# A change to a kernel

A Trainium2 kernel in raw Bass. Each change is traced through the code before it is run; then its result is given, and at the end why.

## The inputs

From the reference program:

~~~python
kernel_name = 'mk_macaron_d1_jaxref_r4_be4fd2'
~~~

The reference program's inputs, by name, type and shape:

~~~text
L0_attn_x: float32 [2, 4096, 256]
L0_attn_Wq: float32 [256, 256]
L0_attn_Wk: float32 [256, 256]
L0_attn_Wv: float32 [256, 256]
L0_attn_Wb: float32 [256, 4]
L0_attn_conv_q_w: float32 [256, 1, 4]
L0_attn_conv_k_w: float32 [256, 1, 4]
L0_attn_conv_v_w: float32 [256, 1, 4]
L0_attn_rms_w: float32 [64]
L0_attn_Wo: float32 [256, 256]
L0_ffn_gate_w: float32 [256, 8]
L0_ffn_w1: float32 [8, 256, 128]
L0_ffn_w2: float32 [8, 128, 256]
L0_ffn_w3: float32 [8, 256, 128]
~~~

## The kernel

This version passes the check below. Parts that the changes do not touch are left out, as marked.

~~~python
from contextlib import ExitStack
import concourse.bass as bass
from concourse import mybir
P = 128
B, L, DM = 2, 4096, 256
NT = B * L // P
KC = DM // P
E, HF = 8, 128
TPB = 4
TB = TPB * P
H, D, KW = 4, 64, 4
PR = H // 2
NB = NT // TPB
GB = 8
NG = NT // GB
NTP = NT + E
NTL = 2 * NTP
# ... lines 18 to 24 stand in the diff
F32R = mybir.dt.float32r
I32 = mybir.dt.int32
# ... lines 27 to 29 left out
def wait(eng, sem, value):
    if not (isinstance(value, int) and value <= 0):
        eng.wait_ge(sem, value)
def pass_by(eng, passed):
    eng.sem_inc(passed, 1)
# ... lines 35 to 42 left out
class Kept:
    def __init__(self, ctx, nc):
        def sb(n, shape, dt=F32):
            return ctx.enter_context(nc.sbuf_tensor(n, shape, dt))
# ... lines 47 to 53 left out
        self.ends = sb("ends", [P, 2, E])
    def semaphore(self, n):
# ... lines 56 to 61 left out
class Fresh:
    def __init__(self, wq, wk, wv, wb, cq, ck, cv, rms_w, wo, gate_w, w1, w2, w3):
# ... lines 64 to 70 stand in the diff
            return ctx.enter_context(nc.sbuf_tensor(f"{name}_{n}", shape, dt))
        def sem(n):
            return kept.semaphore(f"{name}_{n}")
        def sems(n, k):
            return [sem(f"{n}{j}") for j in range(k)]
        ident = kept.ident
# ... lines 77 to 80 left out
        before = sb("before", [P, P])
        ones = sb("ones", [P, P])
        rank = sb("rank", [P, E])
        zero = sb("zero", [P, ROW])
        first_row = sb("first_row", [P, 2, E])
        tile_no = sb("tile_no", [P, 2, NTP])
        tile_row = sb("tile_row", [P, 2, NTP])
# ... lines 88 to 90 left out
        tab = sb("tab", [P, 2, NTL], I32)
        xb = sb("xb", [P, 4, GB, ROW])
        stats = sb("stats", [P, GB, 6])
        mv = sb("mv", [P, 4, GB, 2])
        var_eps = sb("var_eps", [P, GB])
        rstd = sb("rstd", [P, 4, GB])
        xn = sb("xn", [P, 3, GB, DM])
# ... lines 98 to 117 left out
        slot = sb("slot", [P, 2, GB])
# ... lines 119 to 121 left out
        ntile = sb("ntile", [P, 2, 2 * E])
        end1 = sb("end1", [P, 2, 2 * E])
        end2 = sb("end2", [P, 2, 2 * E])
        end4 = sb("end4", [P, 2, 2 * E])
        skip = sb("skip", [P, 2, E - 1])
        past, skipped = (xT[:].rearrange("p h c t -> p (h c t)")[:, n * NTL * (E - 1):(n + 1) * NTL * (E - 1)]
                         .rearrange("p (r t e) -> p r t e", r=2, e=E - 1) for n in range(2))
        rows = sb("rows", [P, 2, NTP])
        expert = sb("expert", [P, 2, NTP])
# ... lines 131 to 136 stand in the diff
        to = sb("to", [P, 8, TPB], I32)
        sil = xn[:, 0, 0:2].rearrange("p j d -> p (j d)").rearrange("p (j h) -> p j h", j=TPB)
        hid = xn[:, 0, 2:6].rearrange("p j d -> p (j d)").rearrange("p (k j h) -> p k j h", k=2, j=TPB)
        hhi = sb("hhi", [P, 2, TB], F32R)
        hlo = sb("hlo", [P, 2, TB], F32R)
        if first_stage:
            astage = flat[:, 6 * TPB * DM:8 * TPB * DM].rearrange("p (j c d) -> p j c d", j=4, c=KC)
# ... lines 144 to 152 left out
        yb = pt("yb", [P, TPB, DM])
# ... lines 154 to 156 left out
        x_loaded = sems("x_loaded", 4)
        consts, cleared, id_set = sem("consts"), sem("cleared"), sem("id_set")
        g_loaded, w_loaded, w_hi, w_lo = (sem(n) for n in ("g_loaded", "w_loaded", "w_hi", "w_lo"))
        stats_part, stats_ready, rstd_part, rstd_ready, xn_ready = (sem(n) for n in (
            "stats_part", "stats_ready", "rstd_part", "rstd_ready", "xn_ready"))
        xT_done, xT_ready, lg_done, lg_read = (sem(n) for n in ("xT_done", "xT_ready", "lg_done", "lg_read"))
        pick, mask_ready, exp_ready, pos_done = (sem(n) for n in ("pick", "mask_ready", "exp_ready", "pos_done"))
        scl_part, scl_ready, row_part, row_made = (sem(n) for n in ("scl_part", "scl_ready", "row_part", "row_made"))
# ... lines 165 to 187 stand in the diff
        def table_row(k, which, engine, most):
            _, got = nc.values_load_multi_w_load_instructions(
                tab[0:1, which, TPB * k:TPB * (k + 1)], engines=[engine], min_val=0, max_val=most,
                skip_runtime_bounds_check_because="the table holds sums of at most seven ones, and rows of the lists")
            return got
        @block.sync
        def _(sp):
            def load_x(m):
# ... lines 196 to 204 stand in the diff
                sp.dma_start(bstage[:], fresh.wb.rearrange("(c p) n -> p c n", p=P)).then_inc(attn_loaded, 16)
                for j, w in enumerate((fresh.ck, fresh.cv, fresh.cq)):
                    sp.dma_start(kept.taps[:, j], w.rearrange("(r p) o k -> p r (o k)", p=P)).then_inc(attn_loaded, 16)
                for h in range(2):
                    sp.dma_start(rms2[h * D:(h + 1) * D, :], fresh.rms_w.rearrange("(d o) -> d o", o=1))\
                      .then_inc(attn_loaded, 16)
            if first_stage:
                load_x(0)
                sp.dma_start(gws[:], fresh.gate_w.rearrange("(c p) e -> p c e", p=P)).then_inc(g_loaded, 16)
                for m in range(1, 4):
                    load_x(m)
            for q in range(KC):
                for h, w in enumerate((fresh.w1, fresh.w3)):
                    sp.dma_start(stage[:, :, q, h * HF:(h + 1) * HF],
                                 w.rearrange("e (c p) h -> c p e h", p=P)[q]).then_inc(w_loaded, 16)
            sp.dma_start(stage[:, :, 2, :], fresh.w2.rearrange("e h d -> h e d")).then_inc(w_loaded, 16)
            if first_stage:
                for m in range(4, NG):
                    load_x(m)
            sp.wait_ge(tab_ready, 1)
            for r in range(2):
                _, ends = nc.values_load_multi_w_load_instructions(
                    fill[0:1, r * E:(r + 1) * E], engines=[mybir.EngineType.SP], min_val=0,
                    max_val=NROWS - (E + 1) * P,
                    skip_runtime_bounds_check_because="a list's end lies in its own part of the rows")
                for e in range(E):
                    n = 1 if e < E - 1 else 1 + E
                    sp.dma_start(xrows[bass.ds(ends[e], n * P)].rearrange("(n p) d -> p n d", p=P),
                                 zero[:].unsqueeze(1).broadcast_to([P, n, ROW])).then_inc(filled, 16)
            sp.wait_ge(filled, 16 * 2 * E)
            sp.wait_ge(tab_ready, 3)
            if first_stage:
                wait_scattered(sp)
            sp.wait_ge(w_lo, E)
            for k in range(NST):
# ... lines 240 to 245 stand in the diff
        def _(pe):
            def turn_tokens(m, h):
                if h == 0:
                    pe.wait_ge(xn_ready, m + 1)
                wait(pe, xT_ready, 2 * (m - 1) + h + 1)
                for j in range(TPB):
                    for q in range(KC):
                        last = pe.transpose(both[:, h, q, j * P:(j + 1) * P],
                                            xn[:, m % 3, TPB * h + j, q * P:(q + 1) * P], ident[:])
# ... lines 255 to 266 left out
            def positions(m):
                pe.wait_ge(consts, CONSTS)
# ... lines 269 to 300 left out
            def turn_hidden(k):
                pe.wait_ge(hid_ready, k + 1)
                if k == 0 and first_stage:
                    pe.wait_ge(lg_read, 2 * NG)
                wait(pe, hhi_ready, k)
                wait(pe, hlo_ready, k)
                for j in range(TPB):
                    last = pe.transpose(ht[:, j * P:(j + 1) * P], hid[:, k % 2, j, :], ident[:])
                last.then_inc(hT_done, 1)
# ... lines 310 to 316 stand in the diff
                                         ws[:, bass.ds(experts[j], 1), a, 2].rearrange("p o d -> p (o d)"),
                                         start=(j % 2 == 0 and t == 0), stop=(t == 2), skip_group_check=True)
                last.then_inc(down_done, 1)
            if first_stage:
# ... lines 321 to 334 left out
            pe.wait_ge(tab_ready, 3)
# ... lines 336 to 351 left out
        def _(dve):
# ... lines 353 to 415 left out
            def row_ends(m):
                factors, addends = (xb[:, m % 4, :, DM + 1 + n:DM + 5:2] for n in range(2))
                dve.tensor_copy(xb[:, m % 4, :, DM], goal[:, GB * m:GB * (m + 1)]).then_inc(row_made, 1)
                dve.wait_ge(scl_ready, m + 1)
                dve.tensor_tensor(factors, scl[:].rearrange("p r j -> p j r"),
                                  rstd[:, m % 4].unsqueeze(2).broadcast_to([P, GB, 2]), ALU.mult).then_inc(row_made, 1)
# ... lines 422 to 424 left out
            def places(m):
                n = ROWS * m
                dve.wait_ge(pos_done, m + 1)
                dve.tensor_tensor(row[:], pos[:, 0:2 * GB * E].rearrange("p (r j e) -> p r j e", r=2, e=E),
                                  nextrow[:, m % 2].unsqueeze(2).broadcast_to([P, 2, GB, E]), ALU.add).then_inc(row_part, 1)
                dve.tensor_tensor(nextrow[:, (m + 1) % 2], nextrow[:, m % 2],
                                  pos[:, 2 * GB * E:2 * (GB + 1) * E].rearrange("p (r e) -> p r e", r=2), ALU.add)\
                   .then_inc(row_part, 1)
                dve.wait_ge(row_part, n + 2)
                dve.tensor_tensor(chosen[:], choice, row[:], ALU.mult).then_inc(row_part, 1)
                dve.wait_ge(row_part, n + 3)
                dve.tensor_reduce(slot[:], chosen[:], AX.X, ALU.add).then_inc(row_part, 1)
# ... lines 437 to 442 stand in the diff
                    dve.wait_ge(row_part, ROWS * NG)
                dve.tensor_copy(fill[:], end.rearrange("p r e -> p (r e)")).then_inc(tab_ready, 1)
                dve.tensor_tensor(count[:], end, first_row[:], ALU.subtract).then_inc(table, 1)
                dve.wait_ge(table, 1)
                dve.tensor_scalar(count_i[:], count[:], P - 1.0, None, ALU.add).then_inc(table, 1)
                dve.wait_ge(table, 2)
                dve.tensor_scalar(count_i[:], count_i[:], 7, None, ALU.arith_shift_right).then_inc(table, 1)
                dve.wait_ge(table, 3)
                dve.tensor_copy(ntile[:, :, E:], count_i[:]).then_inc(table, 1)
                dve.wait_ge(table, 4)
                dve.tensor_scalar(skip[:], ntile[:, :, E:2 * E - 1], -float(P), float(REGION), ALU.mult, ALU.add)\
                   .then_inc(table, 1)
                dve.tensor_tensor(end1[:, :, E:], ntile[:, :, E:], ntile[:, :, E - 1:2 * E - 1], ALU.add).then_inc(table, 1)
                dve.wait_ge(table, 6)
                dve.tensor_tensor(end2[:, :, E:], end1[:, :, E:], end1[:, :, E - 2:2 * E - 2], ALU.add).then_inc(table, 1)
                dve.wait_ge(table, 7)
                dve.tensor_tensor(end4[:, :, E:], end2[:, :, E:], end2[:, :, E - 4:2 * E - 4], ALU.add).then_inc(table, 1)
                dve.wait_ge(table, 8)
                shape = [P, 2, NTP, E - 1]
                dve.tensor_tensor(past, tile_no[:].unsqueeze(3).broadcast_to(shape),
                                  end4[:, :, E:2 * E - 1].unsqueeze(2).broadcast_to(shape), ALU.is_ge).then_inc(table, 1)
                dve.wait_ge(table, 9)
                dve.tensor_tensor(skipped, past, skip[:].unsqueeze(2).broadcast_to(shape), ALU.mult)\
                   .then_inc(table, 1)
                dve.tensor_reduce(expert[:], past, AX.X, ALU.add).then_inc(table, 1)
                dve.wait_ge(table, 11)
                dve.tensor_reduce(rows[:], skipped, AX.X, ALU.add).then_inc(table, 1)
                dve.tensor_copy(tab[:, 0, :], expert[:].rearrange("p r t -> p (r t)")).then_inc(tab_ready, 1)
                dve.wait_ge(table, 12)
                dve.tensor_tensor(tab[:, 1, :], tile_row[:].rearrange("p r t -> p (r t)"),
                                  rows[:].rearrange("p r t -> p (r t)"), ALU.add)\
                   .then_inc(tab_ready, 1)
            def split_low(e):
                dve.wait_ge(w_hi, e + 1)
                dve.tensor_tensor(ws[:, e, 1], stage[:, e], ws[:, e, 0].bitcast(F32), ALU.subtract).then_inc(w_lo, 1)
# ... lines 478 to 484 stand in the diff
                dve.tensor_tensor(xlo[:, k % 2], tr, xhi[:, k % 2].bitcast(F32), ALU.subtract).then_inc(xlo_ready, 1)
            def hidden(k):
                dve.wait_ge(sil_ready, k + 1)
                wait(dve, hT_done, k - 1)
                dve.tensor_tensor(hid[:, k % 2], hp[:, :, HF:], sil, ALU.mult).then_inc(hid_ready, 1)
            def low_hidden(k):
# ... lines 491 to 503 stand in the diff
                    dve.tensor_scalar(astage[:, 3], astage[:, 3], rms2[:, 0:1], None, ALU.mult).then_inc(attn_scaled, 1)
                else:
                    dve.wait_ge(attn_hi, k - 10)
                    hi, lo, raw = attention_sets[k - 11]
                    dve.tensor_tensor(lo, raw, hi.bitcast(F32), ALU.subtract).then_inc(attn_lo, 1)
            if first_stage:
# ... lines 510 to 516 left out
            dve.wait_ge(cleared, 8 if first_stage else 4)
            dve.wait_ge(consts, CONSTS)
# ... lines 519 to 540 left out
            low_part(0)
            goals(1)
# ... lines 543 to 556 stand in the diff
                act.wait_ge(xT_done, 2 * m + h + 1)
                wait(act, lg_done, 2 * (m - 1) + h + 1)
                act.activation(xT[:, h], both[:, h], ACT.Copy).then_inc(xT_ready, 1)
            def exps(m):
                act.wait_ge(pick, PICK * m + 5)
# ... lines 562 to 564 left out
            def split_high(e):
                if e == 0:
                    act.wait_ge(w_loaded, 16 * 5)
                act.activation(ws[:, e, 0], stage[:, e], ACT.Copy).then_inc(w_hi, 1)
            def scaled(k):
                act.wait_ge(row_loaded[k % 5], 16 * TPB * (k // 5 + 1))
# ... lines 571 to 579 left out
            def high_part(k):
                act.wait_ge(tr_done, k + 1)
                wait(act, up_done, k - 1)
                act.activation(xhi[:, k % 2], tr, ACT.Copy).then_inc(xhi_ready, 1)
# ... lines 584 to 586 left out
                act.activation(sil, hp[:, :, 0:HF], ACT.Silu).then_inc(sil_ready, 1)
            def high_hidden(k):
# ... lines 589 to 598 stand in the diff
                hi, _, raw = attention_sets[k - 11]
                act.activation(hi, raw, ACT.Copy).then_inc(attn_hi, 1)
            if first_stage:
# ... lines 602 to 616 left out
            high_part(0)
            scaled(2)
# ... lines 619 to 626 stand in the diff
                if k + 3 < NST:
# ... lines 628 to 634 stand in the diff
                pool.wait_ge(stats_ready, m + 1)
                wait(pool, row_made, 3 * (m - 3))
                pool.tensor_scalar(var_eps[:], mv[:, m % 4, :, 1], EPS, None, ALU.add).then_inc(rstd_part, 1)
                pool.wait_ge(rstd_part, m + 2)
                pool.tensor_tensor(rstd[:, m % 4], var_eps[:], mhalf[:], ALU.pow).then_inc(rstd_ready, 1)
            def scatter(m):
                pool.wait_ge(row_part, ROWS * (m + 1))
                pool.wait_ge(row_made, 3 * (m + 1))
                for r in range(2):
                    for j in range(GB):
                        pool.indirect_dma_start(
                            out=xrows, out_offset=bass.IndirectOffsetOnAxis(ap=slots[:, m % 2, r, j:j + 1], axis=0),
                            in_=xb[:, m % 4, j, :], in_offset=None).then_inc(scattered[m % 4], 16)
                        if m == 0 and r == 0 and j == 3:
# ... lines 649 to 665 stand in the diff
                pool.wait_ge(id_set, 1)
                pool.affine_select(out=ident[:], in_=ident[:], compare_op=ALU.not_equal, fill=1.0, base=0,
                                   pattern=[[-1, P]], channel_multiplier=1).then_inc(id_set, 1)
                inverse_std(0)
                pool.memset(before[:], 1.0).then_inc(consts, 1)
                pool.wait_ge(consts, 1)
                pool.affine_select(out=before[:], in_=before[:], compare_op=ALU.is_ge, fill=0.0, base=-1,
                                   pattern=[[1, P]], channel_multiplier=-1).then_inc(consts, 1)
                pool.memset(ones[:], 1.0).then_inc(consts, 1)
                inverse_std(1)
                pool.iota(rank[:], [[-1, E]], base=E, channel_multiplier=0, allow_small_or_imprecise_dtypes=True)\
                    .then_inc(consts, 1)
                pool.iota(nextrow[:, 0].rearrange("p r e -> p (r e)"), [[REGION, 2 * E]], base=0, channel_multiplier=0,
                          allow_small_or_imprecise_dtypes=True).then_inc(consts, 1)
                pool.iota(goal[:], [[P, NT]], base=0, channel_multiplier=1,
                          allow_small_or_imprecise_dtypes=True).then_inc(consts, 1)
            pool.iota(first_row[:].rearrange("p r e -> p (r e)"), [[REGION, 2 * E]], base=0, channel_multiplier=0,
                      allow_small_or_imprecise_dtypes=True).then_inc(consts, 1)
            pool.iota(tile_no[:], [[0, 2], [1, NTP]], base=0, channel_multiplier=0, allow_small_or_imprecise_dtypes=True)\
                .then_inc(consts, 1)
            for r in range(2):
# ... lines 687 to 694 stand in the diff
                    scatter(m)
                    if m + 3 < NG:
# ... lines 697 to 703 stand in the diff
    NBK = P // SB
    BP = NBK * 2 * H
    NQ = 9
    with ctx:
        def sb(n, shape, dt=F32):
            return ctx.enter_context(nc.sbuf_tensor(f"{name}_{n}", shape, dt))
        def sem(n):
            return kept.semaphore(f"{name}_{n}")
        def sems(n, k):
            return [sem(f"{n}{j}") for j in range(k)]
        wqkv, wbs, wos, taps, ident = kept.wqkv, kept.wbs, kept.wos, kept.taps, kept.ident
        below = sb("below", [P, P])
        upto = sb("upto", [P, P])
        same16 = sb("same16", [P, P])
        same32 = sb("same32", [P, P])
# ... lines 719 to 726 stand in the diff
        rstd = sb("rstd", [P, 2])
        xn = sb("xn", [P, 2, DM])
# ... lines 729 to 774 left out
        xres = sb("xres", [P, 2, 2, DM])
        gws = sb("gws", [P, KC, E])
        colsum = sb("colsum", [P, E])
        before = sb("before", [P, P])
# ... lines 779 to 808 left out
        slot = sb("slot", [P, 2, GB])
        slots = sb("slots", [P, 2, GB], I32)
        xg = sb("xg", [P, GB, ROW])
# ... lines 812 to 814 left out
        tp = pt("tp", [P, 2, 512])
        sc = pt("sc", [P, 2, 512])
# ... lines 817 to 823 stand in the diff
             "stats_part", "stats_ready", "rstd_part", "rstd_ready", "xn_ready", "xT_done", "xhi_ready", "xlo_ready",
             "qkv_done", "beta_done", "hist_ready", "raw_ready", "tap0_ready", "conv_step", "bth_ready", "bT_done",
             "beta_ready", "silu_ready", "kx_ready", "turned", "sq_ready", "ss_ready", "ktok_ready", "kn_ready",
             "rk_ready", "cc_ready", "vtok_ready", "vn_ready"))
        gram_done, gram_read, tx_done, tx_ready, u64_done, tc_ready = (
            sems(n, 2) for n in ("gram_done", "gram_read", "tx_done", "tx_ready", "u64_done", "tc_ready"))
        blocks_out, blocks_in, solve_step, inv_out, r16_ready, tc_part = (sem(n) for n in (
            "blocks_out", "blocks_in", "solve_step", "inv_out", "r16_ready", "tc_part"))
        (n16_ready, n32_ready, x16_done, x16_ready, u16_done, r32_first, r32_ready, r32b_ready, t32_done, x32_done, i32_ready, x32_ready,
         u32_done, tu_part, tu_ready) = (sem(n) for n in (
             "n16_ready", "n32_ready", "x16_done", "x16_ready", "u16_done", "r32_first", "r32_ready", "r32b_ready", "t32_done", "x32_done",
             "i32_ready", "x32_ready", "u32_done", "tu_part", "tu_ready"))
        passed = sem("passed")
        ks_done, r_ready, mid_done, mid_ready, ds_done, s_ready = (
            sems(n, 2) for n in ("ks_done", "r_ready", "mid_done", "mid_ready", "ds_done", "s_ready"))
        osum_ready = sem("osum_ready")
        (o_done, osq_ready, oms_ready, ovar_part, og_ready, on_ready, oT_done, othi_ready, otlo_ready, y_done,
         y_read, res_loaded, stored) = (sem(n) for n in (
             "o_done", "osq_ready", "oms_ready", "ovar_part", "og_ready", "on_ready", "oT_done", "othi_ready",
             "otlo_ready", "y_done", "y_read", "res_loaded", "stored"))
        g_set, g_loaded, colsum_done, colsum_ready = (sem(n) for n in ("g_set", "g_loaded", "colsum_done", "colsum_ready"))
        (gT_done, gT_ready, glg_done, glg_read, gstats_part, gmv_ready, gvar_ready, grstd_ready, gnorm_part, gpick,
         gmask_ready, gexp_ready, gscl_part, gscl_ready, gpos_done, grow_part, grow_made, xg_loaded, gscattered) = (
            sem(n) for n in ("gT_done", "gT_ready", "glg_done", "glg_read", "gstats_part", "gmv_ready", "gvar_ready",
                             "grstd_ready", "gnorm_part", "gpick", "gmask_ready", "gexp_ready", "gscl_part",
                             "gscl_ready", "gpos_done", "grow_part", "grow_made", "xg_loaded", "gscattered"))
# ... lines 850 to 863 stand in the diff
        def steps_of(eng, body):
            def go(i, c, f, g, t, s, u, v):
# ... lines 866 to 876 left out
            for c in range(4):
                go(NS // 4 - 1, c, c < 1, c < 2, c < 3, True, True, True)
            go(NS // 4, 0, False, False, False, False, True, True)
            for c in range(1, 3):
                go(NS // 4, c, False, False, False, False, False, True)
        @block.sync
        def _(sp):
# ... lines 884 to 900 stand in the diff
                sp.dma_start(o_v[m], xres[:, par % 2]).then_inc(stored, 16)
            def load_batch(v):
                n = v[0]
                hold(stored, 64 * (n + 1))
                hold(gscattered, 16 * 2 * GB * n)
                for s in range(2):
                    sp.dma_start(xg[:, s:GB:2, 0:DM], x2_v[n, s]).then_inc(xg_loaded, 16)
# ... lines 908 to 915 left out
            def take_blocks(g):
# ... lines 917 to 919 left out
                sp.dma_start(small[:], n_dram.rearrange("b g r c -> (b g) r c")).then_inc(blocks_in, 16)
            def collect_inverses(g):
# ... lines 922 to 926 left out
                sp.dma_start(r_dram.rearrange("r b g c -> (b g) r c"), inv[:, 1]).then_inc(inv_out, 16)
                hold(r32_first, m)
                hold(r32_ready, m)
                hold(inv_out, 32 * (m + 1))
                for i in range(4):
                    sp.dma_start(r16b[32 * i + SB:32 * (i + 1), i], r_dram[:, 2 * i + 1].rearrange("r g c -> r (g c)"))\
                      .then_inc(r16_ready, 16)
                sp.dma_start(i16[:].rearrange("p i t -> p (i t)").rearrange("p (i t) -> p i t", t=SB)[:, 0:32:10],
                             i_dram[0:NBK:2].rearrange("b g r c -> (g r) b c")).then_inc(r16_ready, 16)
# ... lines 936 to 946 stand in the diff
                    take_blocks(g)
                if s:
                    store_result(s)
                if v and v[1] == 1:
# ... lines 951 to 957 stand in the diff
            hold(gscattered, 16 * 2 * NT)
        @block.tensor
        def _(pe):
            def x_turn(f):
                m = f[0]
                pe.wait_ge(xn_ready, m + 1)
# ... lines 964 to 1198 left out
            def body(f, g, t, s, u, v):
# ... lines 1200 to 1250 left out
                if t and isinstance(t[0], int) and t[0] == 0:
                    column_sums()
            steps_of(pe, body)
        @block.vector
# ... lines 1255 to 1264 stand in the diff
                    last = dve.bn_aggr(mv[:, s, :], stats[:, s, :])
                last.then_inc(stats_ready, 1)
            def norm_in(f):
                m, par, turn = f
# ... lines 1269 to 1275 stand in the diff
                m = f[0]
                dve.wait_ge(xhi_ready, m + 1)
# ... lines 1278 to 1503 left out
            def gate_row_ends(v):
# ... lines 1505 to 1509 left out
                dve.tensor_scalar(xg[:, :, DM], xg[:, :, DM], 4.0 * P, None, ALU.add).then_inc(grow_made, 1)
# ... lines 1511 to 1515 left out
            def gate_places(v):
# ... lines 1517 to 1519 left out
                wait(dve, grow_part, ROWS * n)
                dve.tensor_tensor(row[:], sc[:, 1, 2 * E:a].rearrange("p (r j e) -> p r j e", r=2, e=E),
                                  kept.ends[:].unsqueeze(2).broadcast_to([P, 2, GB, E]), ALU.add).then_inc(grow_part, 1)
                dve.wait_ge(grow_part, ROWS * n + 1)
                dve.tensor_tensor(kept.ends[:], kept.ends[:], sc[:, 1, a:b].rearrange("p (r e) -> p r e", r=2), ALU.add)\
                   .then_inc(grow_part, 1)
                dve.wait_ge(grow_part, ROWS * n + 2)
                dve.tensor_tensor(chosen[:], choice, row[:], ALU.mult).then_inc(grow_part, 1)
                dve.wait_ge(grow_part, ROWS * n + 3)
                dve.tensor_reduce(slot[:], chosen[:], AX.X, ALU.add).then_inc(grow_part, 1)
# ... lines 1530 to 1535 stand in the diff
            def clear_buffers():
                for s in range(2):
                    dve.memset(state[:, s], 0.0).then_inc(s_ready[s], 1)
                for buf in (mid, r16b, i16, i32, tu, r32b):
# ... lines 1540 to 1552 stand in the diff
            dve.wait_ge(zeroed, 1)
            def body(f, g, t, s, u, v):
                more = f and not (isinstance(f[0], int) and f[0] + 1 >= NS)
                if g:
                    if isinstance(g[0], int) and g[0] == 0:
# ... lines 1558 to 1571 left out
                    gate_sums(v)
                if u:
# ... lines 1574 to 1581 stand in the diff
                    norm_stats(after(f))
                if t:
# ... lines 1584 to 1626 left out
                if t and isinstance(t[0], int) and t[0] == 0:
                    column_sums_out()
            steps_of(dve, body)
        @block.scalar
# ... lines 1631 to 1641 stand in the diff
                wait(act, qkv_done, 3 * m)
                act.activation(xhi[:].rearrange("p c t -> p (c t)"), fr[:, 0, :], ACT.Copy).then_inc(xhi_ready, 1)
            def raw_out(f, j):
# ... lines 1645 to 1647 left out
                act.activation(raw[:, j].rearrange("p r s t -> p (r s) t")[:, :, KW - 1:],
                               fr[:, (2, 0, 1)[j], :].rearrange("p (g t) -> p g t", t=P), ACT.Copy).then_inc(raw_ready, 1)
# ... lines 1650 to 1658 left out
            def beta_tanh(f):
# ... lines 1660 to 1662 left out
                act.activation(bth[:], fr[0:H, 1, 0:2 * P], ACT.Tanh, scale=0.5).then_inc(bth_ready, 1)
# ... lines 1664 to 1758 left out
            def body(f, g, t, s, u, v):
                more = f and not (isinstance(f[0], int) and f[0] + 1 >= NS)
# ... lines 1761 to 1803 left out
        def _(pool):
# ... lines 1805 to 1809 left out
            def select(view, pattern, base, mult, op=ALU.is_ge, fill=0.0):
                link(pool.affine_select(out=view, in_=view, compare_op=op, fill=fill, base=base, pattern=pattern,
                                        channel_multiplier=mult))
# ... lines 1813 to 1868 left out
            pool.iota(kept.ends[:].rearrange("p r e -> p (r e)"), [[REGION, 2 * E]], base=0, channel_multiplier=0,
                      allow_small_or_imprecise_dtypes=True).then_inc(g_set, 1)
            pool.iota(xg[:].rearrange("p (c s) d -> p c s d", s=2)[:, :, :, DM], [[P, 4], [L, 2]], base=-4 * P,
                      channel_multiplier=1, allow_small_or_imprecise_dtypes=True).then_inc(g_set, 1)
# ... lines 1873 to 1908 left out
            def out_factor(st):
# ... lines 1910 to 1916 left out
                pool.tensor_tensor(osum[:], ovar[:], oeps[:], ALU.add).then_inc(osum_ready, 1)
# ... lines 1918 to 1921 left out
            def body(f, g, t, s, u, v):
                more = f and not (isinstance(f[0], int) and f[0] + 1 >= NS)
# ... lines 1924 to 1935 left out
                if v and v[1] != 1:
                    last = isinstance(v[0], int) and v[0] == NS // 4 - 1
                    gate_scatter(v, range(16) if last else {2: range(4), 3: range(4, 10), 0: range(10, 16)}[v[1]])
            steps_of(pool, body)
# ... lines 1940 to 1959 stand in the diff
def kernel(**inputs):
# ... lines 1961 to 1976 left out
~~~

## The check

Each version is built for the chip and then run in the instruction-level simulator with its race detector on. The run must end, and the outputs must be finite and agree with the reference within bounds. A version can fail by a data race, a semaphore race, a deadlock, NaN or inf, wrong values, a read of memory that it has not written, or a refusal by the build. The simulator fills memory that was never written with NaN and refuses most reads of bytes that still belong to an earlier tile.

## Change 1, to the kernel above

~~~diff
--- before.py
+++ after.py
@@ -18,7 +18,7 @@
 NSP = NTP // TPB
 NST = 2 * NSP
 REGION = B * L + (E + 1) * P
-ROW = DM + 5
+ROW = DM + 6
 NROWS = 2 * E * REGION
 EPS = 1e-5
 F32 = mybir.dt.float32
@@ -64,7 +64,7 @@
         self.wq, self.wk, self.wv, self.wb, self.wo, self.rms_w = wq, wk, wv, wb, wo, rms_w
         self.cq, self.ck, self.cv = cq, ck, cv
         self.gate_w, self.w1, self.w2, self.w3 = gate_w, w1, w2, w3
-def ffn(nc, name, src, xrows, sums, others_of, kept, fresh, first_stage):
+def ffn(nc, name, src, xrows, partial, sums, kept, fresh, first_stage):
     ctx = ExitStack()
     with ctx:
         def sb(n, shape, dt=F32):
@@ -131,6 +131,7 @@
         xin = raw_w[:, 0:5 * TPB * ROW].rearrange("p (k j d) -> p k j d", k=5, j=TPB)
         flat = xb[:].rearrange("p k j d -> p (k j d)")
         ys = flat[:, 0:4 * TPB * DM].rearrange("p (k j d) -> p k j d", k=4, j=TPB)
+        parts = flat[:, 6 * TPB * DM:8 * TPB * DM].rearrange("p (k j d) -> p k j d", k=2, j=TPB)
         xs = flat[:, 4 * TPB * DM:6 * TPB * DM].rearrange("p (k j d) -> p k j d", k=2, j=TPB)
         xhi = sb("xhi", [P, 2, KC, TB], F32R)
         xlo = sb("xlo", [P, 2, KC, TB], F32R)
@@ -165,23 +166,19 @@
         scattered = sems("scattered", 4)
         table, tab_ready, filled = (sem(n) for n in ("table", "tab_ready", "filled"))
         row_loaded, stored, xs_ready = sems("row_loaded", 5), sems("stored", 4), sem("xs_ready")
+        part_loaded = sems("part_loaded", 2)
         (to_ready, tr_done, xhi_ready, xlo_ready, up_done, sil_ready, hid_ready, hT_done, hhi_ready, hlo_ready,
-         down_done, y_first, y_second) = (sem(n) for n in (
+         down_done, y_ready) = (sem(n) for n in (
              "to_ready", "tr_done", "xhi_ready", "xlo_ready", "up_done", "sil_ready", "hid_ready", "hT_done",
-             "hhi_ready", "hlo_ready", "down_done", "y_first", "y_second"))
+             "hhi_ready", "hlo_ready", "down_done", "y_ready"))
         if first_stage:
             attn_loaded, attn_scaled, attn_hi, attn_lo = (sem(n) for n in (
                 "attn_loaded", "attn_scaled", "attn_hi", "attn_lo"))
-        PICK, ROWS = 11, 5
-        CONSTS = 12 if first_stage else 6
+        PICK, ROWS = 11, 6
+        CONSTS = 13 if first_stage else 7
         TERMS = [(0, 0), (0, 1), (1, 0)]
         x_v = src.rearrange("(n j p) d -> n p j d", j=GB, p=P)
         block = ctx.enter_context(nc.Block())
-        def wait_results(eng, n):
-            if n <= NSP:
-                wait(eng, y_first, n)
-            else:
-                eng.wait_ge(y_second, n - NSP)
         def wait_scattered(eng):
             for b in range(4):
                 eng.wait_ge(scattered[b], 16 * 2 * GB * (NG // 4))
@@ -196,9 +193,19 @@
                 wait(sp, scattered[m % 4], 16 * 2 * GB * (m // 4))
                 sp.dma_start(xb[:, m % 4, :, 0:DM], x_v[m]).then_inc(x_loaded[m % 4], 16)
             def load_rows(k):
-                wait_results(sp, k - 4)
+                wait(sp, y_ready, k - 4)
                 for j, r in enumerate(table_row(k, 1, mybir.EngineType.SP, NROWS - P)):
                     sp.dma_start(xin[:, k % 5, j], xrows[bass.ds(r, P)]).then_inc(row_loaded[k % 5], 16)
+            def load_parts(k):
+                if k == NSP:
+                    for b in range(4):
+                        sp.wait_ge(stored[b], 16 * TPB * ((NSP + 3 - b) // 4))
+                    if first_stage:
+                        sp.wait_ge(attn_lo, 5)
+                elif k > NSP + 1:
+                    sp.wait_ge(y_ready, k - 1)
+                for j, r in enumerate(table_row(k, 1, mybir.EngineType.SP, NROWS - P)):
+                    sp.dma_start(parts[:, k % 2, j], partial[bass.ds(r, P)]).then_inc(part_loaded[k % 2], 16)
             def load_attention_weights():
                 for j, w in enumerate((fresh.wk, fresh.wv, fresh.wq, fresh.wo)):
                     sp.dma_start(astage[:, j], w.rearrange("(c p) n -> p c n", p=P)).then_inc(attn_loaded, 16)
@@ -240,6 +247,10 @@
                 load_rows(k)
                 if first_stage and k == 4:
                     load_attention_weights()
+                if k - 3 >= NSP:
+                    load_parts(k - 3)
+            for k in range(NST - 3, NST):
+                load_parts(k)
             for b in range(4):
                 sp.wait_ge(stored[b], 16 * TPB * ((NST + 3 - b) // 4))
         @block.tensor
@@ -310,7 +321,7 @@
             def down(k, experts):
                 pe.wait_ge(hhi_ready, k + 1)
                 pe.wait_ge(hlo_ready, k + 1)
-                wait_results(pe, k)
+                wait(pe, y_ready, k)
                 for j in range(TPB):
                     for t, (a, b) in enumerate(TERMS):
                         last = pe.matmul(yb[:, j, :], (hhi, hlo)[b][:, k % 2, j * P:(j + 1) * P],
@@ -437,6 +448,7 @@
                 dve.wait_ge(row_part, n + 4)
                 wait(dve, scattered[(m - 2) % 4], 16 * 2 * GB * ((m - 2) // 4 + 1))
                 dve.tensor_copy(slots[:, m % 2], slot[:]).then_inc(row_part, 1)
+                dve.tensor_copy(xb[:, m % 4, :, DM + 5], slot[:, 1]).then_inc(row_part, 1)
             def tile_table():
                 end = nextrow[:, NG % 2] if first_stage else kept.ends[:]
                 if first_stage:
@@ -478,7 +490,7 @@
             def goals(k):
                 dve.wait_ge(row_loaded[k % 5], 16 * TPB * (k // 5 + 1))
                 wait(dve, stored[k % 4], 16 * TPB * (k // 4 - 1))
-                dve.tensor_copy(to[:, k % 8], xin[:, k % 5, :, DM]).then_inc(to_ready, 1)
+                dve.tensor_copy(to[:, k % 8], xin[:, k % 5, :, DM + 5 if k < NSP else DM]).then_inc(to_ready, 1)
             def low_part(k):
                 dve.wait_ge(xhi_ready, k + 1)
                 wait(dve, up_done, k - 1)
@@ -491,13 +503,15 @@
                 dve.wait_ge(hhi_ready, k + 1)
                 wait(dve, down_done, k - 1)
                 dve.tensor_tensor(hlo[:, k % 2], ht[:], hhi[:, k % 2].bitcast(F32), ALU.subtract).then_inc(hlo_ready, 1)
-            def first_results(k):
+            def results(k):
                 dve.wait_ge(down_done, k + 1)
                 if k == 0 and first_stage:
                     wait_scattered(dve)
                 wait(dve, stored[k % 4], 16 * TPB * (k // 4))
-                dve.scalar_tensor_tensor(ys[:, k % 4], yb[:], 0.5, xin[:, k % 5, :, 0:DM], ALU.mult, ALU.add)\
-                   .then_inc(y_first, 1)
+                if k >= NSP:
+                    dve.wait_ge(part_loaded[k % 2], 16 * TPB * ((k - NSP) // 2 + 1))
+                so_far = xin[:, k % 5, :, 0:DM] if k < NSP else parts[:, k % 2]
+                dve.scalar_tensor_tensor(ys[:, k % 4], yb[:], 0.5, so_far, ALU.mult, ALU.add).then_inc(y_ready, 1)
             def split_attention_weights(k):
                 if k == 10:
                     dve.wait_ge(attn_loaded, 16 * 10)
@@ -543,14 +557,15 @@
             low_part(1)
             for k in range(NST):
                 hidden(k)
-                if 0 < k <= NSP:
-                    first_results(k - 1)
+                if k > 0:
+                    results(k - 1)
                 low_hidden(k)
                 if k + 2 < NST:
                     goals(k + 2)
                     low_part(k + 2)
                 if first_stage and 10 <= k < 16:
                     split_attention_weights(k)
+            results(NST - 1)
         @block.scalar
         def _(act):
             def turned(m, h):
@@ -589,10 +604,6 @@
                 act.wait_ge(hT_done, k + 1)
                 wait(act, down_done, k - 1)
                 act.activation(hhi[:, k % 2], ht[:], ACT.Copy).then_inc(hhi_ready, 1)
-            def second_results(k):
-                act.wait_ge(down_done, k + 1)
-                wait(act, stored[k % 4], 16 * TPB * (k // 4))
-                act.activation(ys[:, k % 4], yb[:], ACT.Copy, scale=0.5).then_inc(y_second, 1)
             def round_attention_weights(k):
                 act.wait_ge(attn_loaded, 16 * 10)
                 act.wait_ge(attn_scaled, 1)
@@ -619,8 +630,6 @@
             high_part(1)
             for k in range(NST):
                 silu(k)
-                if k > NSP:
-                    second_results(k - 1)
                 high_hidden(k)
                 if k + 2 < NST:
                     high_part(k + 2)
@@ -628,7 +637,6 @@
                     scaled(k + 3)
                 if first_stage and 11 <= k < 16:
                     round_attention_weights(k)
-            second_results(NST - 1)
         @block.gpsimd
         def _(pool):
             def inverse_std(m):
@@ -649,17 +657,13 @@
                             inverse_std(2)
             def put(k):
                 pool.wait_ge(to_ready, k + 1)
-                wait_results(pool, k + 1)
-                adds = k >= NSP and others_of is None
-                if adds and k == NSP:
-                    for b in range(4):
-                        pool.wait_ge(stored[b], 16 * TPB * ((NSP + 3 - b) // 4))
+                pool.wait_ge(y_ready, k + 1)
                 for j in range(TPB):
                     pool.indirect_dma_start(
-                        out=sums if k < NSP or adds else others_of,
+                        out=partial if k < NSP else sums,
                         out_offset=bass.IndirectOffsetOnAxis(ap=to[:, k % 8, j:j + 1], axis=0),
-                        in_=ys[:, k % 4, j, :], in_offset=None, compute_op=ALU.add if adds else ALU.bypass,
-                        bounds_check=B * L - 1, oob_is_err=False).then_inc(stored[k % 4], 16)
+                        in_=ys[:, k % 4, j, :], in_offset=None,
+                        bounds_check=(NROWS if k < NSP else B * L) - 1, oob_is_err=False).then_inc(stored[k % 4], 16)
             if first_stage:
                 pool.memset(mhalf[:], -0.5).then_inc(rstd_part, 1)
                 pool.memset(ident[:], 0.0).then_inc(id_set, 1)
@@ -687,8 +691,10 @@
                 pool.iota(tile_row[:, r], [[P, NTP]], base=r * E * REGION, channel_multiplier=0,
                           allow_small_or_imprecise_dtypes=True).then_inc(consts, 1)
             pool.memset(zero[:], 0.0).then_inc(consts, 1)
-            pool.wait_ge(consts, CONSTS - 1)
+            pool.wait_ge(consts, CONSTS - 2)
             pool.iota(zero[:, DM:DM + 1], [[1, 1]], base=B * L, channel_multiplier=1,
+                      allow_small_or_imprecise_dtypes=True).then_inc(consts, 1)
+            pool.iota(zero[:, DM + 5:DM + 6], [[1, 1]], base=NROWS, channel_multiplier=1,
                       allow_small_or_imprecise_dtypes=True).then_inc(consts, 1)
             if first_stage:
                 for m in range(NG):
@@ -697,7 +703,7 @@
                         inverse_std(m + 3)
             for k in range(NST):
                 put(k)
-def attention(nc, name, src, others_of, mid_x, dst, xrows, n_dram, i_dram, r_dram, kept, fresh):
+def attention(nc, name, src, dst, xrows, n_dram, i_dram, r_dram, kept, fresh):
     ctx = ExitStack()
     NS = L // P
     SB = 16
@@ -719,8 +725,7 @@
         odd_even = sb("odd_even", [P, 2])
         eye = sb("eye", [BP, SB, SB])
         powers = sb("powers", [P, 2, 2 * H])
-        xin = sb("xin", [P, 4, 2, DM])
-        yin = sb("yin", [P, 2, 2, DM])
+        xin = sb("xin", [P, 2, 2, DM])
         stats = sb("stats", [P, 2, 6])
         mv = sb("mv", [P, 2, 2])
         var_eps = sb("var_eps", [P, 2])
@@ -817,7 +822,6 @@
         ob = pt("ob", [P, 512])
         mask_step, masks, zeroed = (sem(n) for n in ("mask_step", "masks", "zeroed"))
         x_loaded = sems("x_loaded", 2)
-        x_ready, x_stored = (sem(n) for n in ("x_ready", "x_stored"))
         (stats_part, stats_ready, rstd_part, rstd_ready, xn_ready, xT_done, xhi_ready, xlo_ready, qkv_done,
          beta_done, hist_ready, raw_ready, tap0_ready, conv_step, bth_ready, bT_done, beta_ready, silu_ready,
          kx_ready, turned, sq_ready, ss_ready, ktok_ready, kn_ready, rk_ready, cc_ready, vtok_ready, vn_ready) = (sem(n) for n in (
@@ -850,14 +854,12 @@
         block = ctx.enter_context(nc.Block())
         x_v = src.rearrange("(s n p) d -> n p s d", s=2, p=P)
         x2_v = dst.rearrange("(s n c p) d -> n s p c d", s=2, c=4, p=P)
-        y_v = others_of.rearrange("(s n p) d -> n p s d", s=2, p=P)
-        mid_v = mid_x.rearrange("(s n p) d -> n p s d", s=2, p=P)
         o_v = dst.rearrange("(s n p) d -> n p s d", s=2, p=P)
         TERMS = [(0, 0), (0, 1), (1, 0)]
         SOLVE = 2 * SB - 2
         R16 = 16 * 6
         ZEROED = 10
-        NORM, PICK, ROWS = 4, 13, 5
+        NORM, PICK, ROWS = 4, 13, 6
         def after(f):
             m, par, turn = f
             return m + 1, (par + 1) % 4, turn + par % 2
@@ -884,17 +886,12 @@
             def hold(sem, value):
                 wait(sp, sem, value)
                 pass_by(sp, passed)
-            def store_x(f):
-                m, par, _ = f
-                hold(x_ready, m + 1)
-                sp.dma_start(mid_v[m], xin[:, par]).then_inc(x_stored, 16)
             def load_residual(st):
                 m, par, _ = st
                 hold(stored, 16 * (m - 1))
                 hold(gT_done, m - 1)
                 hold(gmv_ready, m - 1)
-                hold(x_stored, 16 * (m + 1))
-                sp.dma_start(xres[:, par % 2], mid_v[m]).then_inc(res_loaded, 16)
+                sp.dma_start(xres[:, par % 2], x_v[m]).then_inc(res_loaded, 16)
             def store_result(st):
                 m, par, _ = st
                 hold(y_read, m + 1)
@@ -936,11 +933,8 @@
                 sp.dma_start(r16[:].rearrange("p g c -> p (g c)"), r_dram.rearrange("r b g c -> b r (g c)"))\
                   .then_inc(r16_ready, 16)
             def body(f, g, t, s, u, v):
-                more = f and not (isinstance(f[0], int) and f[0] + 1 >= NS)
                 if g:
                     spread_blocks(g)
-                if more:
-                    store_x(after(f))
                 if s:
                     load_residual(s)
                 if g:
@@ -951,7 +945,6 @@
                     load_batch(v)
                 if g:
                     collect_inverses(g)
-            store_x((0, 0, 0))
             sp.dma_start(gws[:], fresh.gate_w.rearrange("(c p) e -> p c e", p=P)).then_inc(g_loaded, 16)
             steps_of(sp, body)
             hold(stored, 16 * NS)
@@ -1255,10 +1248,11 @@
         def _(dve):
             def norm_stats(f):
                 m, par, turn = f
-                dve.wait_ge(x_ready, m + 1)
+                dve.wait_ge(x_loaded[par % 2], 16 * (turn + 1))
                 wait(dve, xn_ready, m)
-                for s in range(2):
-                    dve.bn_stats(stats[:, s, :], xin[:, par, s, :]).then_inc(stats_part, 1)
+                pass_by(dve, passed)
+                for s in range(2):
+                    dve.bn_stats(stats[:, s, :], xin[:, par % 2, s, :]).then_inc(stats_part, 1)
                 dve.wait_ge(stats_part, 2 * (m + 1))
                 pass_by(dve, passed)
                 for s in range(2):
@@ -1269,7 +1263,7 @@
                 dve.wait_ge(rstd_ready, m + 1)
                 wait(dve, xT_done, m)
                 for s in range(2):
-                    last = dve.tensor_scalar(xn[:, s, :], xin[:, par, s, :], mv[:, s, 0:1], rstd[:, s:s + 1],
+                    last = dve.tensor_scalar(xn[:, s, :], xin[:, par % 2, s, :], mv[:, s, 0:1], rstd[:, s:s + 1],
                                              ALU.subtract, ALU.mult)
                 last.then_inc(xn_ready, 1)
             def x_low(f):
@@ -1530,6 +1524,7 @@
                 dve.wait_ge(grow_part, ROWS * n + 4)
                 wait(dve, gscattered, 16 * 2 * GB * n)
                 dve.tensor_copy(slots[:], slot[:]).then_inc(grow_part, 1)
+                dve.tensor_copy(xg[:, :, DM + 5], slot[:, 1]).then_inc(grow_part, 1)
             def column_sums_out():
                 dve.wait_ge(colsum_done, 1)
                 dve.tensor_copy(colsum[:], sc[:, 1, 0:E]).then_inc(colsum_ready, 1)
@@ -1540,13 +1535,6 @@
                     dve.memset(buf[:], 0.0).then_inc(zeroed, 1)
                 for buf in (picked, upto2, upto4, upto8):
                     dve.memset(buf[:, :, 0:GB], 0.0).then_inc(zeroed, 1)
-            def add_experts(f):
-                m, par, turn = f
-                dve.wait_ge(x_loaded[par % 2], 32 * (turn + 1))
-                wait(dve, x_ready, m)
-                pass_by(dve, passed)
-                dve.tensor_tensor(xin[:, par], xin[:, par], yin[:, par % 2], ALU.add).then_inc(x_ready, 1)
-            add_experts((0, 0, 0))
             norm_stats((0, 0, 0))
             norm_in((0, 0, 0))
             dve.memset(raw[:], 0.0).then_inc(zeroed, 1)
@@ -1574,8 +1562,6 @@
                     gate_stats(u)
                 if s:
                     out_norm(s)
-                if more:
-                    add_experts(after(f))
                 if t:
                     first_out16(t)
                 if more:
@@ -1631,11 +1617,9 @@
         def _(act):
             def load_x(f):
                 m, par, _ = f
-                wait(act, x_stored, 16 * (m - 3))
-                wait(act, x_ready, m - 1)
+                wait(act, xn_ready, m - 1)
                 pass_by(act, passed)
-                act.dma_start(xin[:, par], x_v[m]).then_inc(x_loaded[par % 2], 16)
-                act.dma_start(yin[:, par % 2], y_v[m]).then_inc(x_loaded[par % 2], 16)
+                act.dma_start(xin[:, par % 2], x_v[m]).then_inc(x_loaded[par % 2], 16)
             def x_high(f):
                 m = f[0]
                 act.wait_ge(xT_done, m + 1)
@@ -1940,20 +1924,19 @@
 def build(nc, x, wq, wk, wv, wb, cq, ck, cv, rms_w, wo, gate_w, w1, w2, w3, out):
     def dram(n, shape):
         return nc.dram_tensor(n, shape, F32, kind="Internal").ap()
-    first_sums, second_results = dram("first_sums", [B * L, DM]), dram("second_results", [B * L, DM])
     x1, x2 = dram("x_after_first", [B * L, DM]), dram("x_after_attention", [B * L, DM])
-    xrows = dram("rows_in", [NROWS, ROW])
+    xrows, partial = dram("rows_in", [NROWS, ROW]), dram("partial_sums", [NROWS, DM])
     n_dram, i_dram = dram("small_blocks", [8, 8, 16, 16]), dram("small_inverses", [8, 8, 16, 16])
     r_dram = dram("small_inverses_turned", [16, 8, 8, 16])
     fresh = Fresh(wq, wk, wv, wb, cq, ck, cv, rms_w, wo, gate_w, w1, w2, w3)
     flat_x, flat_out = x.rearrange("b l d -> (b l) d"), out.rearrange("b l d -> (b l) d")
     with ExitStack() as ctx:
         kept = Kept(ctx, nc)
-        ffn(nc, "ffn1", flat_x, xrows, first_sums, second_results, kept, fresh, True)
+        ffn(nc, "ffn1", flat_x, xrows, partial, x1, kept, fresh, True)
         kept.clear_semaphores()
-        attention(nc, "attn", first_sums, second_results, x1, x2, xrows, n_dram, i_dram, r_dram, kept, fresh)
+        attention(nc, "attn", x1, x2, xrows, n_dram, i_dram, r_dram, kept, fresh)
         kept.clear_semaphores()
-        ffn(nc, "ffn2", x2, xrows, flat_out, None, kept, fresh, False)
+        ffn(nc, "ffn2", x2, xrows, partial, flat_out, kept, fresh, False)
 _INS = ["L0_attn_x", "L0_attn_Wq", "L0_attn_Wk", "L0_attn_Wv", "L0_attn_Wb", "L0_attn_conv_q_w", "L0_attn_conv_k_w",
         "L0_attn_conv_v_w", "L0_attn_rms_w", "L0_attn_Wo", "L0_ffn_gate_w", "L0_ffn_w1", "L0_ffn_w2", "L0_ffn_w3"]
 _OUTS = [((B, L, DM), "float32")]
~~~

### Trace

1. The hunks, in the diff's order.
 - `ROW` 261 to 262 changes the widths of `xb`, `zero`, `xg`, `xin` and `xrows`.
 - `ffn` takes `partial` and drops `others_of`.
 - `parts` is a new view of `flat`, floats 6144 to 8192, with two slots.
 - `part_loaded` is added; `y_first` and `y_second` merge into `y_ready`; `ROWS` is 6 and `CONSTS` 13 or 7.
 - SP: `load_rows` waits on `y_ready`; `load_parts` is new.
 - PE: `down` waits on `y_ready`.
 - DVE: a slot copy to column `DM + 5`; `goals` picks its column by stage; `results` covers all 36 blocks.
 - ACT: `second_results` is removed.
 - Pool: `put` writes `partial`, then `sums`; there is one more iota on `zero`.
 - Attention: `yin`, `mid_x`, `x_ready`, `x_stored` and `add_experts` go; `xin` has two slots; `x_v` is read directly; `xg` gets the extra column.
 - `build`: DRAM `partial_sums` [NROWS, DM] replaces two buffers.

2. Sizes. NTP = 64 + 8 = 72, NSP = 18, NST = 36. `flat` holds 4·8·262 = 8384 floats, so `parts`, ending at 8192, fits. `xb` grows by 128 bytes, `zero` by 4 and `xg` by 32, while attention sheds 8192 bytes with half of `xin` and all of `yin`. `raw_w` must hold 5·4·262 = 5240 floats; its declaration is left out.

3. Constants. In the second FFN the increments are `first_row` 1, `tile_no` 2, `tile_row` 3 and 4, `zero` memset 5. The wait `CONSTS - 2` is 5. The two iotas make 7 and write different columns, so they need no order between them. In the first FFN the total is likewise one higher than before. This closes.

4. Is column `DM + 5` ready and stable when it is scattered? `places(m)` waits for `row_part` n + 4, so `slot` is complete. Both copies increment, and `scatter` waits for `ROWS * (m + 1)`: 6 at m = 0, 48 at m = 7. Reuse of an `xb` slot is behind the SP wait on `scattered[m % 4]` before its load, and DVE processes that load before `places`. The next reduce into `slot` waits for n + 3 of the next batch, which includes both earlier readers. In attention the column copy follows `wait(dve, gscattered, 16 * 2 * GB * n)`. The body of `gate_scatter` is left out, so its use of `ROWS` is not seen.

5. Do the indices agree? List rows are absolute, with regions from 0 and from E·REGION. A first-list row carries `slot[:, 1]`, its token's second-list row. `put(k)` for k < 18 writes `partial` there; later `load_parts` reads `partial[bass.ds(r, P)]` at the same table row from which `load_rows` takes the token. Real tokens match. First-list padding carries NROWS + p = 149504 + p, and the bound NROWS − 1 drops it. Those integers are below 2^24 and exact in fp32.

6. Could `parts` overwrite live data? It shares the floats of `astage`. `load_parts(18)` waits for `attn_lo` 5. Splits run at k = 11 to 15 and each waits for its ACT copy through `attn_hi`, so both readers are finished. Older `xb` traffic is behind `wait_scattered(sp)`. For k = 20, slot 0 was read by `results(18)`, and the wait `y_ready` 19 is exactly its count. That closes the slot reuse.

7. Is `partial` complete before it is loaded? At k = 18 SP waits for `stored` 320, 320, 256, 256, matching 5, 5, 4 and 4 blocks of 64. The Trainium skill's page on DMA says that the full completion count means the data landed. Real rows are ordered.

8. Can this wait lock? `load_parts(18)` follows `load_rows(21)`, which needs only `y_ready` 17. Block 17 therefore has its rows and can be computed and stored without any part. `results(18)` then needs `part_loaded[0]` 64, supplied by `load_parts(18)`. At a middle trip, `load_rows(27)` and `load_parts(24)` both need `y_ready` 23, which needs parts only through block 22. The last three parts, 33 to 35, are issued in the tail loop. There is no cycle. Each part semaphore receives its next 64 only after the reader of the earlier 64 has finished.

9. PSUM and stores. DVE is now the only reader of `yb`; `down(k)` waits for `y_ready` k. `ys[:, k % 4]` waits for `stored[k % 4]` of block k − 4. The row slot `k % 5` is reused at `y_ready` k − 4, hence after `results(k - 5)`. The operands of `scalar_tensor_tensor` are one PSUM and one SBUF tensor, the shape used before.

10. Attention. `load_x(m)` waits for `xn_ready` m − 1, set by `norm_in(m - 2)`, the last reader of that `xin` slot. `norm_stats` waits for 16·(turn + 1), one DMA per visit. `load_residual` reads x1 from DRAM, complete before the stage, and needs no `x_stored`. DVE norms the next block at the end of each body, so an ACT load two ahead finds its count already due; the calls of `load_x` are left out.

11. Who writes every row of `partial` that `load_parts` reads? The only writer is `put(k)` for k < NSP, at rows that hold real second-list tokens. Each list is rounded to 128 rows by `P - 1.0` and the shift, and the table has 72 tiles per choice for 64 tiles of tokens. Thus 72·128 = 9216 rows are loaded and at most 8192 were ever written: at least 1024 rows are padding, whatever the routing. The `filled` DMAs put `zero` into `xrows` only. Nothing clears `partial_sums`, and first-list padding is dropped, so it cannot supply those rows.

12. Does the bound on the final scatter make this harmless? Padding has index B·L + p, so its result would not reach `sums`, and no matmul mixes `parts` across tokens. Output rows alone would stay clean. But the DMA reads never-written DRAM, and `scalar_tensor_tensor` consumes those NaNs as `so_far` for k ≥ 18, making NaN in `ys` before the bound is applied. In the first FFN no earlier stage could have written these rows. The check names a read of unwritten memory as a failure in itself.

13. Weighing. Synchronisation, capacity of the printed views and index arithmetic close. The unwritten `partial` rows are certain on every schedule and are first met by `load_parts` in the first FFN; the NaN in `ys` follows from the same read. The forecast is failure by that read. The main doubt is whether the simulator's check tolerates padding values that never reach an output.

Verdict before the run: it reads memory that it has not written, or goes out of bounds (chance of passing: 36 in 100).

### Result

The version produced NaN or inf.

~~~text
NonfiniteError: partial_sums has 6144 nan elements, 18.75%
~~~

## Trying a fix

Steps 11 and 12 found it. The message's 6144 NaN elements of `partial_sums` are 24 rows of `DM` = 256; 18.75% makes the part examined 32768 elements, one 128-row load. A repair must zero the second lists' padding in `partial` before `load_parts`; the `filled` loop already addresses it.

~~~diff
--- before.py
+++ after.py
@@ -239,5 +239,8 @@
                     sp.dma_start(xrows[bass.ds(ends[e], n * P)].rearrange("(n p) d -> p n d", p=P),
                                  zero[:].unsqueeze(1).broadcast_to([P, n, ROW])).then_inc(filled, 16)
-            sp.wait_ge(filled, 16 * 2 * E)
+                    if r == 1:
+                        sp.dma_start(partial[bass.ds(ends[e], n * P)].rearrange("(n p) d -> p n d", p=P),
+                                     zero[:, 0:DM].unsqueeze(1).broadcast_to([P, n, DM])).then_inc(filled, 16)
+            sp.wait_ge(filled, 16 * 3 * E)
             sp.wait_ge(tab_ready, 3)
             if first_stage:
~~~

The new DMAs zero `partial` from each second list's end, over the same rows that padding `xrows` needs, including `1 + E` tiles after the last list. Real rows lie below the ends. `filled` rises to 384 before `load_rows(0)`, so every `put` and part load comes later. Columns 0 to 255 of `zero` hold no index. The remaining risk is a second fault in left-out lines, such as `gate_scatter`, or extra registers for the runtime addresses. Chance of passing: 80 in 100.

The patched version passed the check.

The run confirms that zeroed second-list padding removes the nonfinite read and that the rest of change 1 passes; the patched version was not run on a chip. The patch removes the read of unwritten rows and keeps the whole change. By the code the zeros change no output on a chip, for the reason given below; what they mend is the read that the check refuses. `load_rows(0)` now also waits for the eight DMAs into `partial`, which only `load_parts` needs. By the code, a semaphore of their own, waited for in `load_parts(NSP)`, would also order them; that form was not run.

## Why change 1 failed

The deciding rule comes from the check and the message: in the simulator float32 DRAM that was never written is NaN, and a DMA load of it fails even where the value reaches no output. Before the change, list rows addressed only `xrows` when read, and the `filled` DMAs covered its padding; results were stored by token index.

By the code a chip would not be harmed (not run): padding has index B·L + p, which `bounds_check` at B·L − 1 drops, and `parts` enters only an elementwise `scalar_tensor_tensor`.

The trace in hindsight. The check reported NaN in the DRAM operand instead of a refused read of unwritten memory. Step 11 decided it: "72·128 = 9216 rows are loaded and at most 8192 were ever written", which recounts correctly. Step 12 followed the same rows to `ys`, but the load was met first. The doubt in step 13, whether padding that never reaches an output is tolerated, is settled: it is not. The patched version passed, so no second fault was hidden behind the first, and the left-out lines behind step 2 (`raw_w`), step 4 (`gate_scatter`) and step 10 (the `load_x` calls) held no failure that the check finds.

To carry over. When partial results move to a new DRAM buffer addressed by padded list rows, count the rows read against the rows written, and check that padding is initialised in that buffer as well as in the original row buffer.
